# A change to a kernel

A Trainium2 kernel in raw Bass. Each change is traced through the code before it is run; then its result is given, and at the end why.

## The inputs

From the reference program:

~~~python
kernel_name = 'mk_vit_tower_cls_d1_tok_img768_r4_08d37b'
~~~

The reference program's inputs, by name, type and shape:

~~~text
x: float32 [16, 3, 96, 96]
cls_tok: float32 [1, 1, 192]
L0_tok_W: float32 [192, 768]
L0_tok_b: float32 [192]
L0_tok_ln_w: float32 [192]
L0_tok_ln_b: float32 [192]
L0_attn_down_W: float32 [192, 96]
L0_attn_down_b: float32 [96]
L0_attn_up_W: float32 [96, 192]
L0_attn_up_b: float32 [192]
L0_attn_f_in_W: float32 [96, 384]
L0_attn_f_conv_w: float32 [192, 4]
L0_attn_f_conv_b: float32 [192]
L0_attn_f_xproj_W: float32 [192, 56]
L0_attn_f_dt_W: float32 [24, 192]
L0_attn_f_dt_b: float32 [192]
L0_attn_f_A_log: float32 [192, 16]
L0_attn_f_D: float32 [192]
L0_attn_f_out_W: float32 [192, 96]
L0_attn_f_ln_g: float32 [96]
L0_attn_f_ln_b: float32 [96]
L0_attn_b_in_W: float32 [96, 384]
L0_attn_b_conv_w: float32 [192, 4]
L0_attn_b_conv_b: float32 [192]
L0_attn_b_xproj_W: float32 [192, 56]
L0_attn_b_dt_W: float32 [24, 192]
L0_attn_b_dt_b: float32 [192]
L0_attn_b_A_log: float32 [192, 16]
L0_attn_b_D: float32 [192]
L0_attn_b_out_W: float32 [192, 96]
L0_attn_b_ln_g: float32 [96]
L0_attn_b_ln_b: float32 [96]
L0_ffn_Wg: float32 [192, 8]
L0_ffn_W1: float32 [8, 192, 1024]
L0_ffn_W2: float32 [8, 512, 192]
~~~

## The kernel

This version passes the check below. Parts that the changes do not touch are left out, as marked.

~~~python
from contextlib import ExitStack
import numpy as np
import concourse.bass as bass
from concourse import mybir
ALU = mybir.AluOpType
ACT = mybir.ActivationFunctionType
AX = mybir.AxisListType
F32 = mybir.dt.float32
BF16 = mybir.dt.bfloat16
F16 = mybir.dt.float16
U32 = mybir.dt.uint32
P = 128
IMAGES, PATCH, SIDE = 16, 16, 6
SEQ = SIDE * SIDE + 1
N = IMAGES * SEQ
HALF = N // 2
TILES = -(-N // P)
NP_ = TILES * P
D = 192
DK = D // 2
PIX = 3 * PATCH * PATCH
PK = PIX // P
BN = 96
DI = 192
CH = 2 * DI
CC = CH // P
NS, TAPS, R = 16, 4, 24
E, TOP, H = 8, 2, 512
CAP = int(1.2 * N / E)
HC = H // P
KSLOTS = E * CAP
# ... lines 32 to 38 stand in the diff
CPAR = C_A + NS
R_TB, R_LW, R_UB, R_G = 0, D, 2 * D, 3 * D
RPAR = R_G + 2 * BN
W_DOWN, W_XS, W_Z, W_UP, W_G = 0, 2 * BN, 2 * BN + CH, 2 * BN + 2 * CH, 2 * BN + 2 * CH + D
W96 = W_G + 2 * E
K_PATCH, K_REAL, K_REV, K_BASE = 0, TILES, 2 * TILES, 2 * TILES + E
KCON = K_BASE + E
XB, XC, XDT = 0, 2 * NS, 4 * NS
XROWS = XDT + 2 * R
def vit_mamba_moe(nc, a):
    with ExitStack() as ctx:
        def sb(name, shape, dt=F32):
            return ctx.enter_context(nc.sbuf_tensor(name, shape, dt))
        def sem(name):
            return ctx.enter_context(nc.semaphore(name))
        xT = sb("xT", [P, PK, NP_])
        tokW = sb("tokW", [P, PK, D])
        chanp = sb("chanp", [P, CC, CPAR])
# ... lines 57 to 62 stand in the diff
        dtw = sb("dtw", [P, CH])
        outw = sb("outw", [P, CC, BN])
        sel = sb("sel", [3 * 2 * NS, SEL, P], BF16)
        ident = sb("ident", [P, P])
        tri = sb("tri", [P, P], BF16)
        ones = sb("ones", [P, P], BF16)
        iota = sb("iota", [P, KSLOTS], F16)
        w1s = [sb(f"w1_{i}", [DK, 2, 2 * H]) for i in range(2)]
        w2s = [sb(f"w2_{i}", [P, HC, D]) for i in range(2)]
        stats = sb("stats", [P, TILES, 2, 6])
        mv = sb("mv", [P, TILES, 2, 2])
        lnv = sb("lnv", [P, TILES, 2])
        rst = sb("rst", [P, TILES, 2])
        nt = sb("nt", [P, TILES, 2])
        h0 = sb("h0", [P, TILES, D])
        zn = sb("zn", [P, TILES, D])
        znT = sb("znT", [DK, 2 * NP_])
        hF = sb("hF", [BN, N])
        hR = sb("hR", [BN, N])
        halfw = sb("halfw", [P, CC, TAPS + 1])
# ... lines 83 to 88 stand in the diff
        ab, ex, lg = xs, th, xc
        xdt = sb("xdt", [P, N])
        bcr = sb("bcr", [4 * NS, N])
        bparts = sb("bparts", [6 * NS, N], BF16)
        cparts = sb("cparts", [6 * NS, N], BF16)
# ... lines 94 to 103 stand in the diff
        bsum = sb("bsum", [BN, 1])
        xfT = znT
        xhi = sb("xhi", [P, TILES, D], F16)
        xlo = sb("xlo", [P, TILES, D], F16)
        xr = sb("xr", [P, TILES, D])
# ... lines 109 to 118 left out
        wts = sb("wts", [P, TOP, TILES])
        psel = sb("psel", [P, TILES, TOP, E])
        pos = sb("pos", [P, TILES, TOP])
        eb = sb("eb", [P, TILES, TOP])
        over = sb("over", [P, TILES, TOP])
# ... lines 124 to 130 stand in the diff
        thg = [dA[i][:, 0:4 * CAP].rearrange("p (q s) -> p q s", q=2) for i in range(2)]
        gt = [dBu[i][:, 0:4 * CAP].rearrange("p (q s) -> p q s", q=2) for i in range(2)]
        act_t = [sb(f"act{i}", [P, HC, 2 * CAP]) for i in range(2)]
        ye = [sb(f"ye{i}", [CAP, TOP, D]) for i in range(2)]
        zrow = sb("zrow", [1, D])
        ybuf = nc.dram_tensor("ybuf", (SLOTS + 1, D), F32, kind="Internal").ap()
        ps = ctx.enter_context(nc.psum_tensor("ps", [P, 8, 512], F32))
        def halves(b):
            return ps[:, b:b + 2, 0:HALF]
        def split(ap):
            return ap.rearrange("p (s c) -> p s c", s=2)
        def img(ap, lo, hi):
            return ap.rearrange("p (i t) -> p i t", t=SEQ)[:, :, lo:hi]
# ... lines 144 to 153 left out
        s_y = sem("embedding_in_psum")
# ... lines 155 to 169 left out
        s_xc = sem("conv_done")
        s_th = sem("tanh_done")
        s_u = sem("u_ready")
        s_zp = sem("z_in_psum")
        s_zth = sem("z_tanh_done")
        s_sz = sem("silu_z_ready")
        s_xp = sem("xproj_in_psum")
        s_xdt = sem("dt_rows_copied")
        s_hi = sem("high_parts")
        s_r1 = sem("first_rests")
        s_mid = sem("middle_parts")
        s_lo = sem("low_parts")
# ... lines 182 to 198 stand in the diff
        s_gate = sem("y_gated")
        s_gr = sem("y_reversed")
        s_o = sem("mixer_out_in_psum")
        s_yn = sem("mixer_normed")
        s_yt = sem("y_transposed")
# ... lines 204 to 220 left out
        s_w = [sem(f"expert_weights{i}") for i in range(2)]
        s_hp = [sem(f"hidden_in_psum{i}") for i in range(2)]
        s_ht = [sem(f"gate_tanh{i}") for i in range(2)]
        s_hg = [sem(f"gate_product{i}") for i in range(2)]
        s_act = [sem(f"hidden_ready{i}") for i in range(2)]
        s_ye = [sem(f"expert_out_in_psum{i}") for i in range(2)]
        s_yec = [sem(f"expert_out_copied{i}") for i in range(2)]
# ... lines 228 to 239 stand in the diff
            sp.dma_start(ident[:], a["ident"]).then_inc(s_id, 16)
            sp.dma_start(xpw[:], a["xpw"]).then_inc(s_xpw, 16)
            sp.dma_start(sel[:], a["sel"]).then_inc(s_sel, 16)
            sp.dma_start(outw[:], a["outw"]).then_inc(s_late, 16)
            sp.dma_start(tri[:], a["tri"]).then_inc(s_route, 16)
            sp.dma_start(ones[:], a["ones"]).then_inc(s_route, 16)
            sp.dma_start(iota[:], a["iota"]).then_inc(s_route, 16)
            for i in range(2):
                sp.dma_start(w1s[i][:], a["W1"][i]).then_inc(s_w[i], 16)
                sp.dma_start(w2s[i][:], a["W2"][i]).then_inc(s_w[i], 16)
            sp.wait_ge(s_zr, 1)
            sp.dma_start(ybuf[SLOTS:SLOTS + 1, :], zrow[:]).then_inc(s_zs, 16)
# ... lines 252 to 254 left out
            with sp.Fori(0, E // 2 - 1) as j:
                for i in range(2):
# ... lines 257 to 260 left out
                    sp.dma_start(w2s[i][:], a["W2"][bass.ds(2 * j + (2 + i), 1)].rearrange("o p k h -> (o p) k h")).then_inc(s_w[i], 16)
            for i in range(2):
                sp.wait_ge(s_yec[i], E // 2 + 1)
                sp.dma_start(yv[E - 2 + i], ye[i][:]).then_inc(s_yst[i], 16)
            for t in range(TILES):
                rows = min(P, N - t * P)
                sp.wait_ge(s_out, t + 1)
                sp.dma_start(a["out"][t * P:t * P + rows, :], back[0:rows, t, 0, :]).then_inc(s_fin, 16)
            sp.wait_ge(s_fin, 16 * TILES)
        @block.gpsimd
        def _(pool):
            nc.gpsimd.memset(dA[0][:], 0.0).then_inc(s_zero, 1)
# ... lines 273 to 288 stand in the diff
                pool.wait_ge(s_yst[i], 16 * (E // 2 + 1))
            for t in range(TILES):
                for k in range(TOP):
# ... lines 292 to 298 stand in the diff
            def link(ins):
                chain[0] += 1
                ins.then_inc(s_a, 1)
                act.wait_ge(s_a, chain[0])
            def log_rstd(n, cols):
                act.wait_ge(s_var, n)
                link(nc.scalar.activation(lnv[:, :, 0:cols], mv[:, :, 0:cols, 1], ACT.Ln))
                nc.scalar.activation(rst[:, :, 0:cols], lnv[:, :, 0:cols], ACT.Exp, scale=-0.5).then_inc(s_rs, 1)
            for k in range(PK):
                act.dma_start(tokW[:, k, :], a["tokW"][:, k, :]).then_inc(s_px[k], 16)
            act.dma_start(rowp[:], a["rowp"].broadcast_to([P, RPAR])).then_inc(s_par, 16)
# ... lines 310 to 319 left out
            nc.scalar.activation(znT[:, 512:1024], ps[0:DK, 6, :], ACT.Copy).then_inc(s_ztc, 1)
            nc.scalar.activation(znT[:, 1024:1280], ps[0:DK, 7, 0:256], ACT.Copy).then_inc(s_ztc, 1)
            act.wait_ge(s_hf, 1)
            nc.scalar.activation(hR[:], hF[:, ::-1], ACT.Copy).then_inc(s_hr, 1)
            act.wait_ge(s_hw, 1)
            for c in range(CC):
                act.wait_ge(s_xs, c + 1)
                link(nc.scalar.activation(split(xs[:, c, :]), halves(2 * c + 2), ACT.Copy))
# ... lines 328 to 371 stand in the diff
            nc.scalar.activation(yT[:, 512:640], ps[0:BN, 4, 0:128], ACT.Identity, bias=bsum[:, 0:1]).then_inc(s_ytc, 1)
            log_rstd(4, 1)
            act.preload_act_table_set("exp_and_others")
            act.wait_ge(s_xt, 3)
            nc.scalar.activation(xfT[:, 512:1024], ps[0:DK, 6, :], ACT.Copy).then_inc(s_xtc, 1)
            nc.scalar.activation(xfT[:, 1024:1280], ps[0:DK, 7, 0:256], ACT.Copy).then_inc(s_xtc, 1)
            nc.scalar.activation(xhi[:], zn[:], ACT.Copy, scale=SPLIT).then_inc(s_xh, 1)
            act.wait_ge(s_m, 1)
            nc.scalar.activation(em[:], dm[:], ACT.Exp).then_inc(s_em, 1)
            act.wait_ge(s_xrr, 1)
            nc.scalar.activation(xlo[:], xr[:], ACT.Copy).then_inc(s_xl, 1)
            for q in range(4):
                act.wait_ge(s_g, 2 * q + 1)
                cols = slice(q * SLOTS // 4, (q + 1) * SLOTS // 4)
                nc.scalar.activation(xgT[:, 0, cols], ps[0:DK, 4 + 2 * (q % 2), 0:SLOTS // 4], ACT.Copy,
# ... lines 387 to 403 stand in the diff
            V = nc.vector
            def link(ins):
                chain[0] += 1
                ins.then_inc(s_v, 1)
                dve.wait_ge(s_v, chain[0])
            def step(ins):
                chain[0] += 1
                ins.then_inc(s_v, 1)
            def settle():
                dve.wait_ge(s_v, chain[0])
            def moments(n, cols, src):
                for t in range(TILES):
                    for d in range(cols):
                        step(V.bn_stats(stats[:, t, d, :], src(t, d)))
                settle()
                for t in range(TILES):
                    for d in range(cols):
                        step(V.bn_aggr(mv[:, t, d, :], stats[:, t, d, :]))
                settle()
                V.tensor_scalar(mv[:, :, 0:cols, 1], mv[:, :, 0:cols, 1], EPS, None, ALU.add).then_inc(s_var, 1)
            def newton(n, cols):
                r, w, v = rst[:, :, 0:cols], nt[:, :, 0:cols], mv[:, :, 0:cols, 1]
# ... lines 426 to 445 stand in the diff
            newton(2, 1)
            for t in range(TILES):
                V.tensor_scalar(zn[:, t, :], h0[:, t, :], mv[:, t, 0, 0:1], rst[:, t, 0:1],
                                ALU.subtract, ALU.mult).then_inc(s_zn, 1)
            dve.wait_ge(s_zn, TILES)
# ... lines 451 to 454 left out
            V.tensor_scalar(halfw[:], chanp[:, :, 0:TAPS + 1], 0.5, None, ALU.mult).then_inc(s_hw, 1)
# ... lines 456 to 460 left out
            for c in range(CC):
                dve.wait_ge(s_xc0, c + 1)
                for k in range(1, TAPS):
                    o = img(xc[:, c, :], k, SEQ)
                    ins = V.scalar_tensor_tensor(o, img(xs[:, c, :], 0, SEQ - k), halfw[:, c, TAPS - 1 - k:TAPS - k], o,
                                                 ALU.mult, ALU.add)
                    if k < TAPS - 1:
                        link(ins)
                    else:
                        ins.then_inc(s_xc, 1)
# ... lines 471 to 521 stand in the diff
            newton(3, 2)
            for t in range(TILES):
                for d in range(2):
                    step(V.tensor_scalar(yn[:, t, d * BN:(d + 1) * BN], o_of(t, d), mv[:, t, d, 0:1], rst[:, t, d:d + 1],
                                         ALU.subtract, ALU.mult))
            settle()
            link(V.tensor_tensor(yn[:], yn[:], rowp[:, None, R_G:R_G + 2 * BN].broadcast_to([P, TILES, 2 * BN]), ALU.mult))
            V.tensor_tensor(yn[:, :, 0:BN], yn[:, :, 0:BN], yn[:, :, BN:2 * BN], ALU.add).then_inc(s_yn, 1)
# ... lines 530 to 546 left out
            for k in range(TOP):
                src = (lgt, lg2)[k]
# ... lines 549 to 582 left out
            for q in range(4):
                dve.wait_ge(s_g, 2 * q + 2)
                cols = slice(q * SLOTS // 4, (q + 1) * SLOTS // 4)
                V.tensor_scalar(xgT[:, 1, cols], ps[0:DK, 5 + 2 * (q % 2), 0:SLOTS // 4], 1.0 / SPLIT, None,
                                ALU.mult).then_inc(s_gc[1], 1)
            for i in range(2):
                dve.sem_inc(s_hg[i], 1)
                dve.sem_inc(s_act[i], 1)
            with dve.Fori(0, E // 2) as j:
                for i in range(2):
                    for s in range(2):
                        dve.wait_ge(s_ht[s], j * 2 + i + 1)
                        V.scalar_tensor_tensor(gt[s][:], thg[s][:], 1.0, ps[:, 2 * s:2 * s + 2, 2 * CAP:4 * CAP],
                                               ALU.add, ALU.mult).then_inc(s_hg[s], 1)
                        dve.wait_ge(s_hg[s], j * 2 + i + 2)
# ... lines 598 to 617 stand in the diff
                for q in range(2 * TILES):
                    k, t = divmod(q, TILES)
                    pe.wait_ge(ready, t + 1 if k == 0 else TILES)
                    last = nc.tensor.transpose(ps[0:DK, 5 + q // 4, (q % 4) * P:(q % 4 + 1) * P],
                                               zn[:, t, k * DK:(k + 1) * DK], ident[:])
                    if q % 4 == 3 or q == 2 * TILES - 1:
                        last.then_inc(done, 1)
# ... lines 625 to 628 left out
            for h in range(2):
                for k in range(2):
                    last = mm(ps[0:BN, h, 0:HALF], w96[:, W_DOWN + k * BN:W_DOWN + (k + 1) * BN],
# ... lines 632 to 634 left out
            def in_proj(col, bank, c, done):
                for lo, hi, src in parts[c]:
                    for h in range(2):
                        last = mm(ps[lo:hi, bank + h, 0:HALF], w96[:, col + c * P + lo:col + c * P + hi],
# ... lines 639 to 651 left out
            for c in range(CC):
                pe.wait_ge(s_u, c + 1)
                for h in range(2):
                    last = mm(ps[0:XROWS, 6 + h, 0:HALF], xpw[:, c, :], u[:, c, h * HALF:(h + 1) * HALF],
                              start=c == 0, stop=c == CC - 1)
            last.then_inc(s_xp, 1)
# ... lines 658 to 664 stand in the diff
                last.then_inc(s_dtp, 1)
            def bcast(bank, parts, idx, done):
                for h in range(2):
                    last = mm(ps[:, bank + h, 0:HALF], sel[:, idx, :].rearrange("p o m -> p (o m)"),
# ... lines 669 to 709 stand in the diff
                mm(of, g[:, 0, rows], outw[:, 0, :], start=True, stop=False)
                mm(of, g[0:64, 1, rows], outw[0:64, 1, :], start=False, stop=True)
                mm(ob, gR[:, 1, rows], outw[:, 2, :], start=True, stop=False)
                mm(ob, gR[64:P, 0, rows], outw[64:P, 1, :], start=False, stop=True).then_inc(s_o, 1)
            pe.wait_ge(s_yn, 1)
            for t in range(TILES):
                nc.tensor.transpose(ps[0:BN, 3 + t // 4, (t % 4) * P:(t % 4 + 1) * P], yn[:, t, 0:BN],
                                    ident[:]).then_inc(s_yt, 1)
# ... lines 718 to 723 left out
            for t in range(TILES):
                for k in range(2):
                    last = mm(ps[:, 4, t * E:(t + 1) * E], xfT[:, k * NP_ + t * P:k * NP_ + (t + 1) * P],
# ... lines 727 to 730 left out
            for t in range(TILES):
                for b in range(t + 1):
                    last = mm(ps[:, 5, t * TOP * E:(t + 1) * TOP * E], tri[:] if b == t else ones[:],
# ... lines 734 to 736 left out
            for q in range(4):
# ... lines 738 to 740 left out
                for k in range(2):
# ... lines 742 to 744 left out
                    for t in range(TILES):
                        for part in (xhi, xlo):
                            last = mm(ps[0:DK, 4 + 2 * (q % 2) + k, 0:SLOTS // 4], part[:, t, k * DK:(k + 1) * DK],
                                      disp[:, t, q * SLOTS // 4:(q + 1) * SLOTS // 4], start=n == 0, stop=n == 2 * TILES - 1)
                            n += 1
                    last.then_inc(s_g, 1)
            for k in range(2):
# ... lines 752 to 779 stand in the diff
    from concourse.bass_utils import run_bass_kernel_spmd
    I = {k: np.asarray(v) for k, v in inputs.items()}
    f32 = np.float32
    def both(name):
        v = np.concatenate([I["L0_attn_f_" + name], I["L0_attn_b_" + name]], axis=0)
        return v.reshape((CC, P) + v.shape[1:]).swapaxes(0, 1)
    x = I["x"].reshape(IMAGES, 3, SIDE, PATCH, SIDE, PATCH).transpose(1, 3, 5, 0, 2, 4).reshape(PIX, IMAGES, SEQ - 1)
    xT = np.zeros((PIX, NP_), f32)
# ... lines 788 to 790 left out
    base[:N].reshape(IMAGES, SEQ, D)[:, 0] = I["cls_tok"].reshape(D)
    chanp = np.concatenate([both("conv_w"), both("conv_b")[..., None], both("dt_b")[..., None], both("D")[..., None],
                            both("A_log")], axis=2)
    rowp = np.concatenate([I["L0_tok_b"], I["L0_tok_ln_w"], I["L0_attn_up_b"], I["L0_attn_f_ln_g"],
                           I["L0_attn_b_ln_g"]])[None]
# ... lines 796 to 801 stand in the diff
    xpw = np.zeros((CH, XROWS), f32)
    dtw = np.zeros((2 * R, CH), f32)
    sel = np.zeros((3, 2, NS, SEL, P), ml_dtypes.bfloat16)
    for d, w in enumerate("fb"):
        xw = I[f"L0_attn_{w}_xproj_W"]
# ... lines 807 to 816 left out
    kcon = np.concatenate([((tok < N) & (tok % SEQ > 0)), tok < N, np.tile(E - np.arange(E), (P, 1)),
                           np.tile(CAP * np.arange(E), (P, 1))], axis=1).astype(f32)
    at = np.arange(P)
    arrays = {
# ... lines 821 to 827 stand in the diff
        "ident": np.eye(P, dtype=f32),
        "tri": (at[:, None] <= at[None, :]).astype(ml_dtypes.bfloat16),
        "ones": np.ones((P, P), ml_dtypes.bfloat16),
        "iota": np.tile(np.arange(KSLOTS), (P, 1)).astype(np.float16),
# ... lines 832 to 842 left out
~~~

## The check

Each version is built for the chip and then run in the instruction-level simulator with its race detector on. The run must end, and the outputs must be finite and agree with the reference within bounds. A version can fail by a data race, a semaphore race, a deadlock, NaN or inf, wrong values, a read of memory that it has not written, or a refusal by the build. The simulator fills memory that was never written with NaN and refuses most reads of bytes that still belong to an earlier tile.

## Change 1, to the kernel above

~~~diff
--- before.py
+++ after.py
@@ -32,7 +32,7 @@
 SLOTS = TOP * KSLOTS
 EPS = 1e-5
 SPLIT = 1024.0
-PAIRS = NS // 2
+QUADS = NS // 4
 SEL = CC * NS
 DROP = 4096.0
 C_W, C_B, C_DTB, C_D, C_A = 0, TAPS, TAPS + 1, TAPS + 2, TAPS + 3
@@ -57,6 +57,7 @@
         rowp = sb("rowp", [P, RPAR])
         base = sb("base", [P, TILES, D])
         kcon = sb("kcon", [P, KCON])
+        brow = sb("brow", [1, NP_ + D])
         col96 = sb("col96", [BN, 3])
         w96 = sb("w96", [BN, W96])
         xpw = sb("xpw", [P, CC, XROWS])
@@ -83,6 +84,8 @@
         xs = sb("xs", [P, CC, N])
         xc = sb("xc", [P, CC, N])
         th = sb("th", [P, CC, N])
+        pix = xT[:].rearrange("p k n -> p (k n)")
+        zs = pix[:, 0:CC * N].rearrange("p (c n) -> p c n", c=CC)
         sz = sb("sz", [P, CC, N])
         mix = sb("mix", [P, 4, CC, N])
         u, uD, dt, du = (mix[:, i] for i in range(4))
@@ -94,10 +97,11 @@
         negA = sb("negA", [P, CC * NS])
         dA = [sb(f"dA{i}", [P, N]) for i in range(2)]
         Bs = [sb(f"Bs{i}", [P, N]) for i in range(2)]
-        dBu = [sb(f"dBu{i}", [P, N]) for i in range(2)]
+        dBu = [sb(f"dBu{i}", [P, N])[:] for i in range(2)] + [pix[:, (CC + i) * N:(CC + i + 1) * N] for i in range(2)]
         hs = [sb(f"hs{i}", [P, N]) for i in range(2)]
         hc = [sb(f"hc{i}", [P, N]) for i in range(2)]
-        g = sb("g", [P, CC, NP_])
+        g = sb("g", [P, 2, NP_])
+        ysb = xc[:, 0, :]
         gR = xs[:].rearrange("p c n -> p (c n)")[:, 0:2 * NP_].rearrange("p (c n) -> p c n", c=2)
         yn = zn
         yT = sb("yT", [BN, NP_])
@@ -124,7 +128,7 @@
         slot = sb("slot", [P, TILES, TOP])
         row = sb("row", [P, TILES, TOP])
         rowu = sb("rowu", [P, TILES, TOP], U32)
-        disp = xT[:].rearrange("p k n -> p (k n)").bitcast(BF16)[:, 0:TILES * SLOTS].rearrange("p (t s) -> p t s", t=TILES)
+        disp = pix.bitcast(BF16)[:, 0:TILES * SLOTS].rearrange("p (t s) -> p t s", t=TILES)
         flat = mix[:].rearrange("p a c n -> p (a c n)")
         xgT = flat[0:DK, 0:2 * SLOTS].rearrange("p (k s) -> p k s", k=2)
         back = flat[:, 2 * CC * N:2 * CC * N + TILES * TOP * D].rearrange("p (t k d) -> p t k d", t=TILES, k=TOP)
@@ -182,17 +186,24 @@
         s_dtp = sem("dt_in_psum")
         s_ab = sem("abs_done")
         s_lg = sem("log_done")
-        s_mxz = sem("relu_done")
+        s_relu = sem("relu_done")
+        s_dt = sem("dt_ready")
+        s_midc = sem("middle_part_of_C")
+        s_loc = sem("low_part_of_C")
         s_du = sem("du_ready")
         s_aexp = sem("A_exponential")
         s_nA = sem("negA_ready")
         s_zero = sem("borders_zeroed")
         s_uD = sem("uD_ready")
+        s_zs = sem("z_copied")
+        s_szh = sem("z_times_tanh")
+        s_ysb = sem("y_copied")
+        s_brow = sem("bias_row_loaded")
         s_B = [sem(f"B_in_psum{i}") for i in range(2)]
         s_C = [sem(f"C_in_psum{i}") for i in range(2)]
         s_Bs = [sem(f"B_copied{i}") for i in range(2)]
         s_dA = [sem(f"dA_ready{i}") for i in range(2)]
-        s_dbu = [sem(f"dBu_ready{i}") for i in range(2)]
+        s_dbu = [sem(f"dBu_ready{i}") for i in range(4)]
         s_scan = [sem(f"scan_done{i}") for i in range(2)]
         s_hc = [sem(f"hC_ready{i}") for i in range(2)]
         s_acc = [sem(f"hC_summed{i}") for i in range(2)]
@@ -228,12 +239,13 @@
         s_yst = [sem(f"expert_out_stored{i}") for i in range(2)]
         s_zs = sem("zero_row_stored")
         s_zr = sem("zero_row_ready")
-        s_back = sem("rows_gathered")
+        s_back = [sem(f"rows_gathered{t}") for t in range(TILES)]
         s_out = sem("result_ready")
         s_fin = sem("result_stored")
         block = ctx.enter_context(nc.Block())
         @block.sync
         def _(sp):
+            sp.dma_start(brow[:], a["brow"]).then_inc(s_brow, 16)
             for k in range(PK):
                 sp.dma_start(xT[:, k, :], a["xT"][:, k, :]).then_inc(s_px[k], 16)
             sp.dma_start(base[:], a["base"]).then_inc(s_par, 16)
@@ -273,16 +285,43 @@
             nc.gpsimd.memset(dA[1][:], 0.0).then_inc(s_zero, 1)
             nc.gpsimd.memset(g[:, :, N:], 0.0).then_inc(s_zero, 1)
             nc.gpsimd.memset(zrow[:], 0.0).then_inc(s_zr, 1)
-            for i in range(2):
+            for c in range(CC):
+                pool.wait_ge(s_u, c + 1)
+                nc.gpsimd.tensor_scalar(uD[:, c, :], u[:, c, :], chanp[:, c, C_D:C_D + 1], None, ALU.mult).then_inc(s_uD, 1)
+            pool.wait_ge(s_r1, 2)
+            pool.wait_ge(s_uD, CC)
+            nc.gpsimd.tensor_copy(cparts[2 * NS:4 * NS, :], bcr[XC:XDT, :]).then_inc(s_midc, 1)
+            pool.wait_ge(s_midc, 1)
+            nc.gpsimd.tensor_tensor(cparts[4 * NS:6 * NS, :], bcr[XC:XDT, :], cparts[2 * NS:4 * NS, :], ALU.subtract).then_inc(s_loc, 1)
+            pool.wait_ge(s_loc, 1)
+            for c in range(CC):
+                pool.wait_ge(s_zth, c + 1)
+                nc.gpsimd.tensor_tensor(sz[:, c, :], sz[:, c, :], zs[:, c, :], ALU.mult).then_inc(s_szh, 1)
+                pool.wait_ge(s_szh, c + 1)
+                nc.gpsimd.tensor_tensor(sz[:, c, :], sz[:, c, :], zs[:, c, :], ALU.add).then_inc(s_sz, 1)
+            pool.wait_ge(s_xc, CC)
+            nc.gpsimd.memset(gR[:, :, N:], 0.0).then_inc(s_zero, 1)
+            def pool_quad(c, q):
+                for i in range(4):
+                    pool.wait_ge(s_Bs[i % 2], q * 2 + (c * 8 + i // 2 + 1))
+                    nc.gpsimd.tensor_tensor(dBu[i], du[:, c, :], Bs[i % 2][:], ALU.mult).then_inc(s_dbu[i], 1)
+            for i in range(4):
                 pool.sem_inc(s_dbu[i], 1)
-            pool.wait_ge(s_du, CC)
-            nc.gpsimd.memset(gR[:, :, N:], 0.0).then_inc(s_zero, 1)
-            for c in range(CC):
-                with pool.Fori(0, PAIRS) as p:
-                    for i in range(2):
-                        pool.wait_ge(s_Bs[i], c * PAIRS + p + 1)
-                        pool.wait_ge(s_scan[i], p + (c * PAIRS + 1))
-                        nc.gpsimd.tensor_tensor(dBu[i][:], du[:, c, :], Bs[i][:], ALU.mult).then_inc(s_dbu[i], 1)
+            for c in range(CC):
+                pool.wait_ge(s_du, c + 1)
+                if c == 0:
+                    with pool.Fori(0, QUADS) as q:
+                        pool_quad(c, q)
+                else:
+                    with pool.Fori(0, QUADS - 1) as q:
+                        pool_quad(c, q)
+                    pool.wait_ge(s_ysb, c)
+                    if c == 1:
+                        nc.gpsimd.tensor_tensor(g[:, 0, 0:N], ysb, sz[:, 0, :], ALU.mult).then_inc(s_gate, 1)
+                    else:
+                        nc.gpsimd.tensor_tensor(g[:, 1, 0:N], ysb, sz[:, 1, :], ALU.mult).then_inc(s_gate, 1)
+                        nc.gpsimd.tensor_tensor(gR[:, 0, 0:N][:, ::-1], ysb, sz[:, 1, :], ALU.mult).then_inc(s_gate, 1)
+                    pool_quad(c, QUADS - 1)
             pool.wait_ge(s_row, 1)
             pool.wait_ge(s_zs, 16)
             for i in range(2):
@@ -292,7 +331,7 @@
                     pool.indirect_dma_start(
                         out=back[:, t, k, :], out_offset=None, in_=ybuf,
                         in_offset=bass.IndirectOffsetOnAxis(ap=rowu[:, t, k:k + 1], axis=0)
-                    ).then_inc(s_back, 16)
+                    ).then_inc(s_back[t], 16)
         @block.scalar
         def _(act):
             chain = [0]
@@ -328,44 +367,57 @@
                 nc.scalar.activation(xc[:, c, :], xs[:, c, :], ACT.Identity, bias=halfw[:, c, TAPS:TAPS + 1],
                                      scale=halfw[:, c, TAPS - 1:TAPS]).then_inc(s_xc0, 1)
             for c in range(CC):
-                act.wait_ge(s_zp, c + 1)
-                nc.scalar.activation(split(sz[:, c, :]), halves(2 * c), ACT.Tanh, scale=0.5).then_inc(s_zth, 1)
                 act.wait_ge(s_xc, c + 1)
                 nc.scalar.activation(th[:, c, :], xc[:, c, :], ACT.Tanh).then_inc(s_th, 1)
+                act.wait_ge(s_zp, c + 1)
+                nc.scalar.activation(split(sz[:, c, :]), halves(2 * c), ACT.Tanh, scale=0.5)
+                nc.scalar.activation(split(zs[:, c, :]), halves(2 * c), ACT.Copy).then_inc(s_zth, 1)
             act.preload_act_table_set("natural_log_exp_and_others")
             nc.scalar.activation(negA[:].rearrange("p (c n) -> p c n", c=CC), chanp[:, :, C_A:C_A + NS], ACT.Exp).then_inc(s_aexp, 1)
             act.wait_ge(s_xp, 1)
             nc.scalar.activation(split(xdt[XDT:XROWS, :]), ps[XDT:XROWS, 6:8, 0:HALF], ACT.Copy).then_inc(s_xdt, 1)
             nc.scalar.activation(split(bparts[2 * NS:4 * NS, :]), ps[XB:XC, 6:8, 0:HALF], ACT.Copy).then_inc(s_hi, 1)
             nc.scalar.activation(split(cparts[0:2 * NS, :]), ps[XC:XDT, 6:8, 0:HALF], ACT.Copy).then_inc(s_hi, 1)
-            act.wait_ge(s_r1, 1)
-            nc.scalar.activation(bparts[0:2 * NS, :], bcr[XB:XC, :], ACT.Copy).then_inc(s_mid, 1)
-            act.wait_ge(s_r1, 2)
-            nc.scalar.activation(cparts[2 * NS:4 * NS, :], bcr[XC:XDT, :], ACT.Copy).then_inc(s_mid, 1)
             for c in range(CC):
                 act.wait_ge(s_dtp, c + 1)
-                link(nc.scalar.activation(split(ab[:, c, :]), halves(2 * c), ACT.Abs, bias=chanp[:, c, C_DTB:C_DTB + 1]))
-                s_ab_here = nc.scalar.activation(ex[:, c, :], ab[:, c, :], ACT.Exp, scale=-1.0)
-                s_ab_here.then_inc(s_ab, 1)
+                nc.scalar.activation(split(ab[:, c, :]), halves(2 * c), ACT.Abs, bias=chanp[:, c, C_DTB:C_DTB + 1]).then_inc(s_ab, 1)
+                if c == 0:
+                    act.wait_ge(s_r1, 1)
+                    nc.scalar.activation(bparts[0:2 * NS, :], bcr[XB:XC, :], ACT.Copy).then_inc(s_mid, 1)
+            for c in range(CC):
                 act.wait_ge(s_ab, c + 1)
+                link(nc.scalar.activation(ex[:, c, :], ab[:, c, :], ACT.Exp, scale=-1.0))
                 nc.scalar.activation(lg[:, c, :], ex[:, c, :], ACT.Ln, bias=1.0).then_inc(s_lg, 1)
             act.wait_ge(s_zero, 3)
             act.wait_ge(s_nA, 1)
-            act.wait_ge(s_du, CC)
-            with act.Fori(0, CC) as c:
-                with act.Fori(0, PAIRS) as p:
-                    for i in range(2):
-                        act.wait_ge(s_scan[i], c * PAIRS + p + 1)
-                        dtc = dt[:, bass.ds(c, 1), :].rearrange("p o n -> p (o n)")
-                        nc.scalar.activation(img(dA[i][:], 1, SEQ), img(dtc, 1, SEQ), ACT.Exp,
-                                             scale=negA[:, bass.ds(c * NS + p * 2 + i, 1)]).then_inc(s_dA[i], 1)
-                        act.wait_ge(s_B[i], c * PAIRS + p + 1)
-                        act.wait_ge(s_dbu[i], c * PAIRS + p + 1)
-                        nc.scalar.activation(split(Bs[i][:]), halves(2), ACT.Copy).then_inc(s_Bs[i], 1)
-            for c in range(1, CC):
-                lo = 64 if c == 1 else 0
-                act.wait_ge(s_gate, c + 1)
-                nc.scalar.activation(gR[lo:P, c - 1, 0:N], g[lo:P, c, N - 1::-1], ACT.Copy).then_inc(s_gr, 1)
+            def copy_b(slot, uses):
+                act.wait_ge(s_B[slot], uses)
+                nc.scalar.activation(split(Bs[slot][:]), halves(2), ACT.Copy).then_inc(s_Bs[slot], 1)
+            def act_quad(c, q, copies, mid=None):
+                for i in range(4):
+                    act.wait_ge(s_scan[i % 2], q * 2 + (c * 8 + i // 2 + 1))
+                    nc.scalar.activation(img(dA[i % 2][:], 1, SEQ), img(dt[:, c, :], 1, SEQ), ACT.Exp,
+                                         scale=negA[:, bass.ds(q * 4 + (c * NS + i), 1)]).then_inc(s_dA[i % 2], 1)
+                    if i < copies:
+                        act.wait_ge(s_dbu[i], q + (c * QUADS + 2))
+                        copy_b(i % 2, q * 2 + (c * 8 + i // 2 + 2))
+                    if i == 1 and mid:
+                        mid()
+            def copy_y(c):
+                for i in range(2):
+                    act.wait_ge(s_acc[i], 8 * (c + 1) + 1)
+                if c > 0:
+                    act.wait_ge(s_gate, c)
+                nc.scalar.activation(split(ysb), halves(0), ACT.Copy, scale=0.5).then_inc(s_ysb, 1)
+            copy_b(0, 1)
+            copy_b(1, 1)
+            for c in range(CC):
+                act.wait_ge(s_dt, c + 1)
+                if c > 0:
+                    act_quad(c, 0, 4, lambda: copy_y(c - 1))
+                with act.Fori(min(c, 1), QUADS - (c == CC - 1)) as q:
+                    act_quad(c, q, 4)
+            act_quad(CC - 1, QUADS - 1, 2)
             log_rstd(3, 2)
             act.wait_ge(s_yt, TILES)
             nc.scalar.activation(yT[:, 0:512], ps[0:BN, 3, :], ACT.Identity, bias=bsum[:, 0:1]).then_inc(s_ytc, 1)
@@ -387,17 +439,26 @@
                                      scale=1.0 / SPLIT).then_inc(s_gc[0], 1)
             for i in range(2):
                 act.sem_inc(s_yec[i], 1)
-            with act.Fori(0, E // 2) as j:
-                for i in range(2):
-                    for s in range(2):
-                        act.wait_ge(s_hp[s], j * 2 + i + 1)
-                        act.wait_ge(s_hg[s], j * 2 + i + 1)
-                        nc.scalar.activation(thg[s][:], ps[:, 2 * s:2 * s + 2, 2 * CAP:4 * CAP], ACT.Tanh,
-                                             scale=0.5).then_inc(s_ht[s], 1)
-                    act.wait_ge(s_ye[i], j + 2)
-                    act.wait_ge(s_yst[i], j * 16 + 16)
-                    nc.scalar.activation(ye[i][:], ps[0:CAP, 4 + i, 0:TOP * D].rearrange("p (k d) -> p k d", k=TOP),
-                                         ACT.Copy).then_inc(s_yec[i], 1)
+            def gate_tanh(j, i):
+                for s in range(2):
+                    act.wait_ge(s_hp[s], j * 2 + (i + 1))
+                    act.wait_ge(s_hg[s], j * 2 + (i + 1))
+                    nc.scalar.activation(thg[s][:], ps[:, 2 * s:2 * s + 2, 2 * CAP:4 * CAP], ACT.Tanh,
+                                         scale=0.5).then_inc(s_ht[s], 1)
+            def copy_out(j, i):
+                act.wait_ge(s_ye[i], j + 2)
+                act.wait_ge(s_yst[i], j * 16 + 16)
+                nc.scalar.activation(ye[i][:], ps[0:CAP, 4 + i, 0:TOP * D].rearrange("p (k d) -> p k d", k=TOP),
+                                     ACT.Copy).then_inc(s_yec[i], 1)
+            gate_tanh(0, 0)
+            with act.Fori(0, E // 2 - 1) as j:
+                gate_tanh(j, 1)
+                copy_out(j, 0)
+                gate_tanh(j + 1, 0)
+                copy_out(j, 1)
+            gate_tanh(E // 2 - 1, 1)
+            copy_out(E // 2 - 1, 0)
+            copy_out(E // 2 - 1, 1)
         @block.vector
         def _(dve):
             chain = [0]
@@ -426,20 +487,15 @@
                 dve.wait_ge(s_var, n)
                 dve.wait_ge(s_rs, n)
                 link(V.tensor_tensor(w, r, r, ALU.mult))
-                link(V.tensor_tensor(w, w, v, ALU.mult))
-                link(V.tensor_scalar(w, w, -0.5, 1.5, ALU.mult, ALU.add))
-                link(V.tensor_tensor(r, r, w, ALU.mult))
+                link(V.scalar_tensor_tensor(w, w, -0.5, v, ALU.mult, ALU.mult))
+                link(V.scalar_tensor_tensor(r, w, 1.5, r, ALU.add, ALU.mult))
+            dve.wait_ge(s_y, TILES)
+            moments(1, 1, lambda t, d: ps[:, t, 0:D])
+            newton(1, 1)
+            for t in range(TILES):
+                step(V.tensor_scalar(h0[:, t, :], ps[:, t, 0:D], mv[:, t, 0, 0:1], rst[:, t, 0:1], ALU.subtract, ALU.mult))
+            settle()
             dve.wait_ge(s_par, 48)
-            for t in range(TILES):
-                dve.wait_ge(s_y, t + 1)
-                step(V.tensor_tensor(h0[:, t, :], ps[:, t, 0:D], rowp[:, R_TB:R_TB + D], ALU.add))
-            settle()
-            moments(1, 1, lambda t, d: h0[:, t, :])
-            newton(1, 1)
-            link(V.tensor_tensor(rst[:, :, 0], rst[:, :, 0], kcon[:, K_PATCH:K_PATCH + TILES], ALU.mult))
-            for t in range(TILES):
-                step(V.tensor_scalar(h0[:, t, :], h0[:, t, :], mv[:, t, 0, 0:1], rst[:, t, 0:1], ALU.subtract, ALU.mult))
-            settle()
             link(V.tensor_tensor(h0[:], h0[:], rowp[:, None, R_LW:R_LW + D].broadcast_to([P, TILES, D]), ALU.mult))
             link(V.tensor_tensor(h0[:], h0[:], base[:], ALU.add))
             moments(2, 1, lambda t, d: h0[:, t, :])
@@ -471,51 +527,50 @@
             for c in range(CC):
                 dve.wait_ge(s_th, c + 1)
                 V.scalar_tensor_tensor(u[:, c, :], th[:, c, :], 1.0, xc[:, c, :], ALU.add, ALU.mult).then_inc(s_u, 1)
-            for c in range(CC):
-                dve.wait_ge(s_zth, c + 1)
-                V.scalar_tensor_tensor(split(sz[:, c, :]), split(sz[:, c, :]), 1.0, halves(2 * c), ALU.add,
-                                       ALU.mult).then_inc(s_sz, 1)
             dve.wait_ge(s_hi, 1)
             V.tensor_tensor(split(bcr[XB:XC, :]), ps[XB:XC, 6:8, 0:HALF], split(bparts[2 * NS:4 * NS, :]), ALU.subtract).then_inc(s_r1, 1)
             dve.wait_ge(s_hi, 2)
             V.tensor_tensor(split(bcr[XC:XDT, :]), ps[XC:XDT, 6:8, 0:HALF], split(cparts[0:2 * NS, :]), ALU.subtract).then_inc(s_r1, 1)
-            dve.wait_ge(s_mid, 1)
-            V.tensor_tensor(bparts[4 * NS:6 * NS, :], bcr[XB:XC, :], bparts[0:2 * NS, :], ALU.subtract).then_inc(s_lo, 1)
-            dve.wait_ge(s_mid, 2)
-            V.tensor_tensor(cparts[4 * NS:6 * NS, :], bcr[XC:XDT, :], cparts[2 * NS:4 * NS, :], ALU.subtract).then_inc(s_lo, 1)
             dve.wait_ge(s_aexp, 1)
             V.tensor_scalar(negA[:], negA[:], -1.0, None, ALU.mult).then_inc(s_nA, 1)
             for c in range(CC):
-                dve.wait_ge(s_u, c + 1)
-                V.tensor_scalar(uD[:, c, :], u[:, c, :], chanp[:, c, C_D:C_D + 1], None, ALU.mult).then_inc(s_uD, 1)
                 dve.wait_ge(s_ab, c + 1)
-                link(V.tensor_scalar(split(dt[:, c, :]), halves(2 * c), chanp[:, c, C_DTB:C_DTB + 1], 0.0, ALU.add, ALU.max))
+                V.tensor_scalar(split(dt[:, c, :]), halves(2 * c), chanp[:, c, C_DTB:C_DTB + 1], 0.0, ALU.add, ALU.max).then_inc(s_relu, 1)
+                if c == 0:
+                    dve.wait_ge(s_mid, 1)
+                    V.tensor_tensor(bparts[4 * NS:6 * NS, :], bcr[XB:XC, :], bparts[0:2 * NS, :], ALU.subtract).then_inc(s_lo, 1)
+            for c in range(CC):
+                dve.wait_ge(s_relu, c + 1)
                 dve.wait_ge(s_lg, c + 1)
-                link(V.tensor_tensor(dt[:, c, :], dt[:, c, :], lg[:, c, :], ALU.add))
+                V.tensor_tensor(dt[:, c, :], dt[:, c, :], lg[:, c, :], ALU.add).then_inc(s_dt, 1)
+                dve.wait_ge(s_dt, c + 1)
                 V.tensor_tensor(du[:, c, :], dt[:, c, :], u[:, c, :], ALU.mult).then_inc(s_du, 1)
-            dve.wait_ge(s_sz, CC)
             dve.wait_ge(s_zero, 3)
             for i in range(2):
                 dve.sem_inc(s_scan[i], 1)
                 dve.sem_inc(s_hc[i], 1)
-            with dve.Fori(0, CC) as c:
-                with dve.Fori(0, PAIRS) as p:
+            def dve_quad(c, q):
+                for pair in range(2):
+                    uses = q * 2 + (c * 8 + pair)
                     for i in range(2):
-                        dve.wait_ge(s_dA[i], c * PAIRS + p + 1)
-                        dve.wait_ge(s_dbu[i], c * PAIRS + p + 2)
-                        dve.wait_ge(s_hc[i], c * PAIRS + p + 1)
-                        V.tensor_tensor_scan(hs[i][:], dA[i][:], dBu[i][:], 0.0, ALU.mult, ALU.add).then_inc(s_scan[i], 1)
+                        dve.wait_ge(s_dA[i], uses + 1)
+                        dve.wait_ge(s_dbu[2 * pair + i], q + (c * QUADS + 2))
+                        dve.wait_ge(s_hc[i], uses + 1)
+                        V.tensor_tensor_scan(hs[i][:], dA[i][:], dBu[2 * pair + i], 0.0, ALU.mult, ALU.add).then_inc(s_scan[i], 1)
                     for i in range(2):
-                        dve.wait_ge(s_C[i], c * PAIRS + p + 1)
-                        dve.wait_ge(s_acc[i], c * PAIRS + p + 1)
-                        dve.wait_ge(s_scan[i], c * PAIRS + p + 2)
+                        dve.wait_ge(s_C[i], uses + 1)
+                        dve.wait_ge(s_acc[i], uses + 1)
+                        dve.wait_ge(s_scan[i], uses + 2)
                         V.tensor_tensor(split(hc[i][:]), split(hs[i][:]), halves(4 + 2 * i), ALU.mult).then_inc(s_hc[i], 1)
-                for i in range(2):
-                    dve.wait_ge(s_acc[i], (c + 1) * PAIRS + 1)
-                V.scalar_tensor_tensor(
-                    g[:, bass.ds(c, 1), 0:N].rearrange("p o (s n) -> p (o s) n", s=2),
-                    halves(0), 0.5, sz[:, bass.ds(c, 1), :].rearrange("p o (s n) -> p (o s) n", s=2),
-                    ALU.mult, ALU.mult).then_inc(s_gate, 1)
+            for c in range(CC):
+                with dve.Fori(0, QUADS) as q:
+                    dve_quad(c, q)
+            dve.wait_ge(s_sz, CC)
+            dve.wait_ge(s_zero, 4)
+            for i in range(2):
+                dve.wait_ge(s_acc[i], 8 * CC + 1)
+            V.scalar_tensor_tensor(split(gR[:, 1, 0:N][:, ::-1]), halves(0), 0.5, split(sz[:, 2, :]),
+                                   ALU.mult, ALU.mult).then_inc(s_gr, 1)
             dve.wait_ge(s_o, TILES)
             o_of = lambda t, d: ps[:, d, t * BN:(t + 1) * BN]
             moments(3, 2, o_of)
@@ -598,20 +653,21 @@
                         dve.wait_ge(s_ye[i], j + 1)
                         V.scalar_tensor_tensor(act_t[i][:, 2 * s:2 * s + 2, :], gt[s][:], 0.5,
                                                ps[:, 2 * s:2 * s + 2, 0:2 * CAP], ALU.mult, ALU.mult).then_inc(s_act[s], 1)
-            dve.wait_ge(s_back, 16 * TILES * TOP)
-            for t in range(TILES):
-                step(V.scalar_tensor_tensor(h0[:, t, :], back[:, t, 0, :], wts[:, 0, t:t + 1], h0[:, t, :], ALU.mult, ALU.add))
-            settle()
-            for t in range(TILES):
+            for t in range(TILES):
+                dve.wait_ge(s_back[t], 16 * TOP)
+                link(V.scalar_tensor_tensor(h0[:, t, :], back[:, t, 0, :], wts[:, 0, t:t + 1], h0[:, t, :], ALU.mult, ALU.add))
                 V.scalar_tensor_tensor(back[:, t, 0, :], back[:, t, 1, :], wts[:, 1, t:t + 1], h0[:, t, :],
                                        ALU.mult, ALU.add).then_inc(s_out, 1)
         @block.tensor
         def _(pe):
             mm = nc.tensor.matmul
+            pe.wait_ge(s_brow, 16)
+            for t in range(TILES):
+                mm(ps[:, t, 0:D], brow[:, t * P:(t + 1) * P], brow[:, NP_:NP_ + D], start=True, stop=False)
             for k in range(PK):
                 pe.wait_ge(s_px[k], 32)
                 for t in range(TILES):
-                    last = mm(ps[:, t, 0:D], xT[:, k, t * P:(t + 1) * P], tokW[:, k, :], start=k == 0, stop=k == PK - 1)
+                    last = mm(ps[:, t, 0:D], xT[:, k, t * P:(t + 1) * P], tokW[:, k, :], start=False, stop=k == PK - 1)
                     if k == PK - 1:
                         last.then_inc(s_y, 1)
             def transpose_rows(ready, done):
@@ -658,7 +714,7 @@
             pe.wait_ge(s_dtw, 16)
             pe.wait_ge(s_xdt, 1)
             for c in range(CC):
-                pe.wait_ge(s_sz, c + 1)
+                pe.wait_ge(s_zth, c + 1)
                 for h in range(2):
                     last = mm(ps[:, 2 * c + h, 0:HALF], dtw[XDT:XROWS, c * P:(c + 1) * P],
                               xdt[XDT:XROWS, h * HALF:(h + 1) * HALF], start=True, stop=True)
@@ -669,41 +725,44 @@
                               parts[:, h * HALF:(h + 1) * HALF], start=True, stop=True)
                 last.then_inc(done, 1)
             pe.wait_ge(s_sel, 16)
-            pe.wait_ge(s_lo, 2)
-            pe.wait_ge(s_du, 2)
+            pe.wait_ge(s_lo, 1)
+            pe.wait_ge(s_relu, 2)
             bcast(2, bparts, slice(0, 1), s_B[0])
-            pe.wait_ge(s_du, CC)
-            bcast(4, cparts, slice(0, 1), s_C[0])
-            pe.wait_ge(s_Bs[0], 1)
-            bcast(2, bparts, slice(1, 2), s_B[1])
-            bcast(6, cparts, slice(1, 2), s_C[1])
+            pe.wait_ge(s_relu, CC)
+            pe.wait_ge(s_loc, 1)
+            for k in range(1, 4):
+                pe.wait_ge(s_Bs[(k - 1) % 2], (k - 1) // 2 + 1)
+                bcast(2, bparts, slice(k, k + 1), s_B[k % 2])
+                if k < 3:
+                    bcast(2 + 2 * k, cparts, slice(k - 1, k), s_C[k - 1])
             pe.wait_ge(s_uD, CC)
             for i in range(2):
                 pe.sem_inc(s_acc[i], 1)
-            def add_state(i, pairs_done):
-                pe.wait_ge(s_hc[i], pairs_done + 1)
-                for h in range(2):
-                    last = mm(ps[:, h, 0:HALF], ident[:], hc[i][:, h * HALF:(h + 1) * HALF],
-                              start=False, stop=False, skip_group_check=True)
-                last.then_inc(s_acc[i], 1)
+            def pe_quad(c, q, ahead=4):
+                for i in range(4):
+                    pe.wait_ge(s_hc[i % 2], q * 2 + (c * 8 + i // 2 + 2))
+                    for h in range(2):
+                        last = mm(ps[:, h, 0:HALF], ident[:], hc[i % 2][:, h * HALF:(h + 1) * HALF],
+                                  start=False, stop=False, skip_group_check=True)
+                    last.then_inc(s_acc[i % 2], 1)
+                    if i < 2 + ahead // 2:
+                        bcast(4 + 2 * (i % 2), cparts, bass.ds(q * 4 + (c * NS + i + 2), 1), s_C[i % 2])
+                    if ahead:
+                        pe.wait_ge(s_Bs[(i + 1) % 2], q * 2 + (c * 8 + (i + 3) // 2 + 1))
+                        bcast(2, bparts, bass.ds(q * 4 + (c * NS + i + 4), 1), s_B[i % 2])
             for c in range(CC):
                 if c > 0:
-                    pe.wait_ge(s_gate, c)
+                    pe.wait_ge(s_ysb, c)
                 for h in range(2):
                     mm(ps[:, h, 0:HALF], ident[:], uD[:, c, h * HALF:(h + 1) * HALF],
                        start=True, stop=False, skip_group_check=True)
-                done = c * PAIRS
-                with pe.Fori(0, PAIRS if c < CC - 1 else PAIRS - 1) as p:
-                    for i in range(2):
-                        pe.wait_ge(s_Bs[1 - i], p + (done + 1 + i))
-                        bcast(2, bparts, bass.ds(p * 2 + (c * NS + 2 + i), 1), s_B[i])
-                        add_state(i, p + (done + 1))
-                        bcast(4 + 2 * i, cparts, bass.ds(p * 2 + (c * NS + 2 + i), 1), s_C[i])
-            for i in range(2):
-                add_state(i, CC * PAIRS)
+                with pe.Fori(0, QUADS - (c == CC - 1)) as q:
+                    pe_quad(c, q)
+            pe_quad(CC - 1, QUADS - 1, ahead=0)
             pe.wait_ge(s_late, 16)
-            pe.wait_ge(s_gr, 2)
+            pe.wait_ge(s_gate, 3)
             pe.wait_ge(s_zero, 4)
+            pe.wait_ge(s_gr, 1)
             for t in range(TILES):
                 rows = slice(t * P, (t + 1) * P)
                 of, ob = (ps[:, d, t * BN:(t + 1) * BN] for d in range(2))
@@ -752,28 +811,37 @@
                 pe.wait_ge(s_gc[k], 4)
             for i in range(2):
                 pe.sem_inc(s_ye[i], 1)
-            with pe.Fori(0, E // 2) as j:
-                for i in range(2):
-                    pe.wait_ge(s_w[i], j * 32 + 32)
-                    for s in range(2):
-                        pe.wait_ge(s_act[s], j * 2 + i + 1)
-                        for q in range(2 * s, 2 * s + 2):
-                            for half in range(2):
-                                for k in range(2):
-                                    src = xgT[:, k, :].rearrange("p (k e c) -> p e k c", k=TOP, e=E)[:, bass.ds(2 * j + i, 1)]
-                                    col = half * H + q * P
-                                    last = mm(ps[:, q, half * 2 * CAP:(half + 1) * 2 * CAP].rearrange("p (k c) -> p k c", k=TOP),
-                                              w1s[i][:, k, col:col + P], src.rearrange("p o k c -> p (o k) c"),
-                                              start=k == 0, stop=k == 1)
-                        last.then_inc(s_hp[s], 1)
-                    pe.wait_ge(s_yec[i], j + 1)
-                    for s in range(2):
-                        pe.wait_ge(s_act[s], j * 2 + i + 2)
-                    for k in range(TOP):
-                        for q in range(HC):
-                            last = mm(ps[0:CAP, 4 + i, k * D:(k + 1) * D], act_t[i][:, q, k * CAP:(k + 1) * CAP],
-                                      w2s[i][:, q, :], start=q == 0, stop=q == HC - 1)
-                    last.then_inc(s_ye[i], 1)
+            def up(j, i):
+                pe.wait_ge(s_w[i], j * 32 + 32)
+                for s in range(2):
+                    pe.wait_ge(s_act[s], j * 2 + (i + 1))
+                    for q in range(2 * s, 2 * s + 2):
+                        for half in range(2):
+                            for k in range(2):
+                                src = xgT[:, k, :].rearrange("p (k e c) -> p e k c", k=TOP, e=E)[:, bass.ds(j * 2 + i, 1)]
+                                col = half * H + q * P
+                                last = mm(ps[:, q, half * 2 * CAP:(half + 1) * 2 * CAP].rearrange("p (k c) -> p k c", k=TOP),
+                                          w1s[i][:, k, col:col + P], src.rearrange("p o k c -> p (o k) c"),
+                                          start=k == 0, stop=k == 1)
+                    last.then_inc(s_hp[s], 1)
+            def down(j, i):
+                pe.wait_ge(s_yec[i], j + 1)
+                for s in range(2):
+                    pe.wait_ge(s_act[s], j * 2 + (i + 2))
+                for k in range(TOP):
+                    for q in range(HC):
+                        last = mm(ps[0:CAP, 4 + i, k * D:(k + 1) * D], act_t[i][:, q, k * CAP:(k + 1) * CAP],
+                                  w2s[i][:, q, :], start=q == 0, stop=q == HC - 1)
+                last.then_inc(s_ye[i], 1)
+            up(0, 0)
+            with pe.Fori(0, E // 2 - 1) as j:
+                up(j, 1)
+                down(j, 0)
+                up(j + 1, 0)
+                down(j, 1)
+            up(E // 2 - 1, 1)
+            down(E // 2 - 1, 0)
+            down(E // 2 - 1, 1)
 def kernel(**inputs):
     import concourse.bacc as bacc
     import ml_dtypes
@@ -796,6 +864,7 @@
     col96 = np.stack([I["L0_attn_down_b"], I["L0_attn_f_ln_b"], I["L0_attn_b_ln_b"]], axis=1)
     def rows96(w):
         return w.reshape(2, DK, -1).transpose(1, 0, 2).reshape(DK, -1)
+    brow = np.concatenate([((np.arange(NP_) < N) & (np.arange(NP_) % SEQ > 0)).astype(f32), I["L0_tok_b"]])[None]
     fi, bi = I["L0_attn_f_in_W"], I["L0_attn_b_in_W"]
     w96 = np.concatenate([rows96(I["L0_attn_down_W"]), fi[:, :DI], bi[:, :DI], fi[:, DI:], bi[:, DI:],
                           I["L0_attn_up_W"], rows96(I["L0_ffn_Wg"])], axis=1)
@@ -821,7 +890,7 @@
         "xT": xT.reshape(PK, P, NP_).transpose(1, 0, 2),
         "tokW": I["L0_tok_W"].T.reshape(PK, P, D).transpose(1, 0, 2),
         "base": base.reshape(TILES, P, D).transpose(1, 0, 2),
-        "chanp": chanp, "rowp": rowp, "col96": col96, "w96": w96, "kcon": kcon,
+        "chanp": chanp, "rowp": rowp, "col96": col96, "w96": w96, "kcon": kcon, "brow": brow,
         "xpw": xpw.reshape(CC, P, XROWS).transpose(1, 0, 2), "dtw": dtw,
         "outw": both("out_W"),
         "sel": sel.reshape(6 * NS, SEL, P),
~~~

### Trace

1. Hunks in order.
- Constants: PAIRS becomes QUADS = 4; N = 592, NP_ = 640, CC = 3, CAP = 88.
- Buffers: `brow` [1, 832] is new. `pix` is a flat view of xT (3840 columns). `zs` is pix 0:1776. dBu[2] and dBu[3] are pix 1776:2368 and 2368:2960. `g` shrinks to two planes, and `ysb` is xc[:, 0, :].
- Semaphores: s_mxz goes; s_relu, s_dt, s_midc, s_loc, s_szh, s_ysb and s_brow arrive. s_dbu grows to four and s_back becomes one per tile. s_zs is bound twice.
- SP: loads brow first.
- Pool: takes over uD, the C middle and low parts, and the z product. The gR border memset moves; the dBu loop is in quads; Pool also gates g and gR.
- ACT: tanh order, zs copy, Abs/Exp/Ln split into two loops, quads, copy_y, pipelined experts.
- DVE: shorter newton, moments straight from PSUM banks 0-4, sz and uD removed, quads, last gR plane, per-tile tail.
- PE: bias matmul with K = 1, quads, up/down pipeline. Host: brow array.

2. Duplicate name. `s_zs = sem("z_copied")` is rebound later by `s_zs = sem("zero_row_stored")`. The bodies run after both, so `pool.wait_ge(s_zs, 16)` and the SP store use the second object. The first has no user; zs is signalled by s_zth. The buffer zs is a different name.

3. Does reusing xT for zs and dBu[2:4] overtake its readers? The patch matmuls read xT and then raise s_y. DVE waits `s_y, TILES` before the norms that feed the transposes and the projections behind s_zp. ACT writes zs only after `act.wait_ge(s_zp, c + 1)`. dBu[3] ends at 2960, below 3840. That dependence chain closes it.

4. Bias row. PE waits s_brow at 16, then issues start=True on each of banks 0 to 4 and start=False for all k. One group per bank clears its bits once. Padded and cls rows have product zero plus zero pixels, so mean and variance are 0 and h0 is 0. Dropping the K_PATCH multiply therefore changes no value there.

5. newton: w = r*r, then (w*-0.5)*v, then (w+1.5)*r. This is the old formula in three operations, each followed by link.

6. Are the four dBu slots reused too early? For state k, Pool waits only on s_Bs of k and, per channel, s_du. ACT copies B for state k+2 at index k, after `act.wait_ge(s_scan[i % 2], q * 2 + (c * 8 + i // 2 + 1))`. With the seed of 1 this means scan k-2 is finished. State k+2 and state k-2 share slot (k+2)%4, so the old contents are consumed. At q = 0, c = 0, i = 2: the wait is for 2, meaning scan 0 is done, then B of state 4 is copied into Bs[0], and dBu[0] may be rewritten. The wait `s_dbu[i], q + (c * QUADS + 2)` shows that Pool has read Bs before its overwrite.

7. Scan counts. For c = 0, q = 0, pair = 1, i = 1: s_dA[1] >= 2, s_dbu[3] >= 2 (seed 1 plus one), s_hc[1] >= 2. A middle trip, c = 1, q = 2, pair 0: uses = 12, s_dbu[0] >= 8, which is seed plus seven products, the seventh being this one. For the last trip, c = 2, q = 3: ACT's i = 0, 1 copies cover states 46 and 47, and PE runs ahead = 0 with C broadcasts for i < 2. The counts match.

8. ysb and lg. lg is xc, so ysb overlaps lg[:, 0]. DVE reads lg[:, 0] before s_dt reaches 1, and ACT's copy_y(0) sits after `act.wait_ge(s_dt, 2)`. For c = 1, `act.wait_ge(s_gate, 1)` covers Pool's read. Banks 0 and 1 are restarted by PE only after s_ysb.

9. The moved gR memset. gR is `xs[:].rearrange(...)[:, 0:2 * NP_]`, two planes of 640. Its borders are flat columns 592:640 and 1232:1280. In xs planes of 592 these are xs[:, 1, 0:48] and xs[:, 2, 48:96]. The unchanged line `ab, ex, lg = xs, th, xc` makes them ab[:, 1, 0:48] and ab[:, 2, 48:96], live scratch for the softplus.

10. Who orders that memset against ab? Formerly `pool.wait_ge(s_du, CC)` stood before it, and du comes after lg, which comes after ex, which reads ab. That wait is removed. Now it has `pool.wait_ge(s_xc, CC)`, behind Pool's waits on s_u, s_r1, s_zth and its own s_uD, s_midc, s_loc, s_szh. The ACT-side events Pool knows, s_hi through s_r1 and s_zth, all precede the Abs loop.

11. In the other direction: ACT writes `split(ab[:, c, :])` after `act.wait_ge(s_dtp, c + 1)`. PE raises s_dtp after s_zth, s_xdt and s_dtw. `act.wait_ge(s_r1, 1)` and s_mid come from DVE or ACT. Neither s_sz, s_loc nor s_zero is waited on before the Abs writes, nor before the Exp reads. `act.wait_ge(s_zero, 3)` comes later and is met by the first three memsets.

12. So Pool's write of xs[:, 1, 0:48] and xs[:, 2, 48:96] is unordered with ACT's Abs write and Exp read of the same bytes. The Trainium skill's overview says engines are independent unless a semaphore orders them. If the memset lands between Abs and Exp, |x| becomes 0 and dt is wrong for those tokens; if before Abs, the zero borders are lost. Timing is close: Pool has six elementwise passes of 592 before the memset, while ACT runs Abs in that window.

13. Remaining places. g[:, :, N:] is memset at the start in its own buffer. DVE waits s_zero 4 and s_sz before writing gR[:, 1]. Pool reads uD, cparts and SBUF only; its PSUM reads go through ysb, so no Pool operand is in PSUM. Pool's C low part reads two inputs from partition 32 and writes at 64; the Trainium skill does not say whether such an offset is refused, and this is a residual build risk. SBUF grows by 3328 bytes for brow and falls by 2560 for g, which is small. The expert pipeline keeps up(j+1, 0) behind s_act counts, and down(j, 1) waits s_act at 2j+3, which act of (j, 1) gives with the seed.

14. Weighing. The slot rotation, seeds and aliases of xT and xc close. The memset into ab is unordered on every schedule, in a region whose former guard was deleted. Forecast: the race detector reports Pool's gR border memset against ACT's access to ab in xs; wrong values could be the visible effect behind it.

Verdict before the run: it fails with a data race (chance of passing: 5 in 100).

### Result

The version failed with a data race.

~~~text
RaceCondition: Single-core race (core 0)
WRITE(xs) without proper synchronization with prior op READ(xs) which is Activation instruction #45, but this WRITE is only synchronized with Activation instructions through #38.
Prior Instruction I-372 : ACT Activation wait:S[abs_done]>=2 out=[dt.float32@th_set+592:[[1776, 128], [1, 592]]] in=[dt.float32@xs_set+592:[[1776, 128], [1, 592]], 0, -1, 0] func=ActivationFunctionType.Exp  update:S[scalar_chain]++1
Current Instruction I-170 :  PL Memset wait:S[conv_done]>=3 out=[dt.float32@xs_set+592:[[1776, 128], [640, 2], [1, 48]]] mode=Const constant=0  update:S[borders_zeroed]++1
~~~

## Trying a fix

Step 12 found this fault. I-170 is Pool's gR border memset, starting at xs offset 592 with two runs of 48, after conv_done>=3; I-372 is ACT's c = 1 Exp reading ab[:, 1, :] from offset 592. The repair must order the memset after every Exp; s_du at CC does.

~~~diff
--- before.py
+++ after.py
@@ -301,5 +301,4 @@
                 nc.gpsimd.tensor_tensor(sz[:, c, :], sz[:, c, :], zs[:, c, :], ALU.add).then_inc(s_sz, 1)
             pool.wait_ge(s_xc, CC)
-            nc.gpsimd.memset(gR[:, :, N:], 0.0).then_inc(s_zero, 1)
             def pool_quad(c, q):
                 for i in range(4):
@@ -310,4 +309,6 @@
             for c in range(CC):
                 pool.wait_ge(s_du, c + 1)
+                if c == CC - 1:
+                    nc.gpsimd.memset(gR[:, :, N:], 0.0).then_inc(s_zero, 1)
                 if c == 0:
                     with pool.Fori(0, QUADS) as q:
~~~

At c = 2 Pool has waited for s_du 3, which follows s_lg 3 and so every Abs, Exp and Ln. The early waits need only s_zero 3; DVE and PE ask for 4 after the scans, so no cycle arises, and the fourth increment still follows the first three on Pool. No count or space changes. The remaining risk is a later fault in the quads, the gating or the expert pipeline that this race hid. Chance of passing: 77 in 100.

The patched version passed the check.

The run confirms that the race is gone and that the version with both hunks passes; the patched version was not run on a chip. It cures the fault: the memset now follows the `pool.wait_ge(s_du, c + 1)` of the last channel. It gives up the early memset, which now runs between the products of channels 1 and 2. The `pool.wait_ge(s_xc, CC)` left behind no longer protects anything that s_du does not.

## Why change 1 failed

A write through one name of a buffer has to follow the last read and the last write of the old contents of the same bytes, under whichever name they are made. Here that comes from `ab, ex, lg = xs, th, xc`. Before the change `pool.wait_ge(s_du, CC)` protected the memset, since du follows Ln and Exp.

The overview page of the Trainium skill calls unsynced concurrent access by independent engines a real hazard, so a chip could get wrong dt values in those columns (not run).

The trace in hindsight. The forecast was right. Steps 9 to 12 decided it: the alias, the removed wait and the missing order all match the message.

Step 12: "Pool has six elementwise passes of 592 before the memset" is false. There are eleven: three uD, two for C, six for z.

Step 6: "Pool waits only on s_Bs of k and, per channel, s_du" is false. For c > 0, `pool.wait_ge(s_ysb, c)` stands before the last quad.

Step 13: "Pool reads uD" is false; Pool reads u and writes uD.

Step 4's zero pixels rest on left-out host lines. The patched version keeps the operand offsets that step 13 doubted, so the build accepts them.

To carry over. When a change moves a write to an aliased buffer or changes the waits before it, list every name of those bytes and check that the write is still ordered after the last read and the last write of the old contents under each name, here ab as well as xs.
